# A change to a kernel

A Trainium2 kernel in raw Bass. Each change is traced through the code before it is run; then its result is given, and at the end why.

## The inputs

The reference program's inputs, by name, type and shape:

~~~text
x: float32 [16, 128, 128]
ctx_1024: float32 [16, 77, 128]
mask_Bx1x1xS2_ik0: int32 [16, 1, 1, 77]
L0_xattn_Wq: float32 [128, 128]
L0_xattn_bq: float32 [128]
L0_xattn_Wk: float32 [128, 128]
L0_xattn_bk: float32 [128]
L0_xattn_Wv: float32 [128, 128]
L0_xattn_bv: float32 [128]
L0_xattn_Wo: float32 [128, 128]
L0_xattn_bo: float32 [128]
L0_ffn_centroids: float32 [8, 128]
L0_ffn_ln_g: float32 [8, 128]
L0_ffn_ln_b: float32 [8, 128]
L0_ffn_w1: float32 [8, 512, 128]
L0_ffn_b1: float32 [8, 512]
L0_ffn_w2: float32 [8, 128, 512]
L0_ffn_b2: float32 [8, 128]
L1_xattn_Wq: float32 [128, 128]
L1_xattn_Wk: float32 [128, 128]
L1_xattn_Wv: float32 [128, 128]
L1_xattn_gru_wih: float32 [384, 128]
L1_xattn_gru_whh: float32 [384, 128]
L1_xattn_gru_bih: float32 [384]
L1_xattn_gru_bhh: float32 [384]
L1_xattn_slot_norm_w: float32 [128]
L1_xattn_input_norm_w: float32 [128]
L1_ffn_Wg: float32 [128, 8]
L1_ffn_bg: float32 [8]
L1_ffn_W1: float32 [8, 128, 512]
L1_ffn_b1: float32 [8, 512]
L1_ffn_W2: float32 [8, 512, 128]
L1_ffn_b2: float32 [8, 128]
~~~

## The kernel

This version passes the check below. Parts that the changes do not touch are left out, as marked.

~~~python
from contextlib import ExitStack
import numpy as np
import concourse.bass as bass
from concourse import mybir
F32 = mybir.dt.float32
BF16 = mybir.dt.bfloat16
I32 = mybir.dt.int32
ALU = mybir.AluOpType
ACT = mybir.ActivationFunctionType
X = mybir.AxisListType.X
P = 128
B, S, D = 16, 128, 128
M = 77
H, HD = 16, 8
HV = HD + 1
E, F = 8, 512
FC = F // P
TILES = B * S // P + E - 1
HEAD_GROUPS = ((0, 6), (6, 5), (11, 5))
# ... lines 20 to 32 left out
G = GROUP * S
# ... lines 34 to 36 left out
SLOT_STEPS = ITERS * NG
R_BV, R_BO, R_BG = 0, 128, 256
R_ALL = 264
def need(eng, sem, count):
    if not (isinstance(count, int) and count <= 0):
        eng.wait_ge(sem, count)
def skewed(eng, first, main, last, step):
    lo, hi = main
    for t in range(first, lo):
        step(t, t % 2)
    with eng.Fori(0, (hi - lo) // 2) as i:
        for k in range(2):
            step(i * 2 + (lo + k), (lo + k) % 2)
    for t in range(hi, last + 1):
        step(t, t % 2)
# ... lines 52 to 60 left out
def build(nc, a, out):
    with ExitStack() as ctx:
        def sb(name, shape, dt=F32):
            return ctx.enter_context(nc.sbuf_tensor(name, shape, dt))
        first = ExitStack()
        second = ExitStack()
        def sb1(name, shape, dt=F32):
            return first.enter_context(nc.sbuf_tensor(name, shape, dt))
        def sb2(name, shape, dt=F32):
            return second.enter_context(nc.sbuf_tensor(name, shape, dt))
        def sem(name):
            return ctx.enter_context(nc.semaphore(name))
        bank = [ctx.enter_context(nc.psum_tensor(f"bank{i}", [P, 512], F32)) for i in range(8)]
# ... lines 74 to 78 left out
        gates = sb("gates", [P, 2, E])
        negp = sb("negp", [3, 1])
        ones3 = sb("ones3", [3, P], BF16)
# ... lines 82 to 84 left out
        ctx_ms = sb("ctx_ms", [M, B])
        ctx_ln = sb("ctx_ln", [M, B])
        ctx_r = sb("ctx_r", [M, B])
# ... lines 88 to 94 stand in the diff
        def pair(name, shape, dt=F32):
            return [sb(f"{name}{i}", shape, dt) for i in range(2)]
        xh_all = sb("xh_all", [P, B, D])
        res_all = sb("res_all", [P, B, D])
        aff_all = sb("aff_all", [P, B, E])
# ... lines 100 to 116 left out
        tile_e = sb("tile_e", [P, TILES])
        tile_tab = sb("tile_tab", [P, TILES], I32)
        share = sb("share", [P, B])
# ... lines 120 to 126 stand in the diff
        bias3 = sb("bias3", [3, E * EB], BF16)
        att = pair("att", [M + 1, G])
        ones_f = sb("ones_f", [P, P])
        brz = sb("brz", [P, 2])
        bhn = sb("bhn", [P, 1])
        def pair1(name, shape, dt=F32):
            return [sb1(f"{name}{i}", shape, dt) for i in range(2)]
# ... lines 134 to 146 stand in the diff
        mv = pair1("mv", [P, 2])
        lnv = pair1("lnv", [P, 1])
        rstd = pair1("rstd", [P, 1])
        xn = pair1("xn", [P, D])
        xnT = pair1("xnT", [P, S])
        qT = pair1("qT", [P, S])
        xbo = pair1("xbo", [P, D])
        kblk = pair1("kblk", [P, H, M])
        smax = pair1("smax", [P, H])
        probs = pair1("probs", [P, H, M])
        pT = pair1("pT", [M, 4, S])
        rden = pair1("rden", [P, H])
        o_sb = pair1("o_sb", [P, D])
        oT = pair1("oT", [P, S])
        x1 = pair1("x1", [P, D])
        st1 = pair1("st1", [P, 6])
        mv1 = pair1("mv1", [P, 2])
        lnv1 = pair1("lnv1", [P, 1])
        rstd1 = pair1("rstd1", [P, 1])
        xin = pair1("xin", [P, D])
        st2 = pair1("st2", [P, 6])
        mv2 = pair1("mv2", [P, 2])
        lnv2 = pair1("lnv2", [P, 1])
        rstd2 = pair1("rstd2", [P, 1])
        xinT = pair1("xinT", [P, S])
# ... lines 172 to 174 left out
        tile_rows = sb2("tile_rows", [P, TILES, D])
        xt, xtT, hid, hidT = ([sb2(f"{n}{i}", shape) for i in range(2)] for n, shape in (("xt", [P, D]), ("xtT", [P, P]), ("hid", [P, F]), ("hidT", [P, FC, P])))
# ... lines 177 to 206 left out
        ld_const, ld_rows, ld_x, ld_ctx, ld_w1 = sem("ld_const"), sem("ld_rows"), sem("ld_x"), sem("ld_ctx"), sem("ld_w1")
        ld_ctxT = [sem("ld_ctxT0"), sem("ld_ctxT1")]
        memset_ready = sem("memset_ready")
        mask_ready, neg_ready, kproj, kT_ready, kT_mask = (sem(n) for n in ("mask_ready", "neg_ready", "kproj", "kT_ready", "kT_mask"))
        small_ready, abproj, ab_ready = sem("small_ready"), sem("abproj"), sem("ab_ready")
        ctxsq_ready, ctxms_ready, ctxln_ready, ctxr_ready = (sem(n) for n in ("ctxsq_ready", "ctxms_ready", "ctxln_ready", "ctxr_ready"))
        cproj, v_ready, vw_ready, kq_ready, kqT_done, kqT_ready = (sem(n) for n in ("cproj", "v_ready", "vw_ready", "kq_ready", "kqT_done", "kqT_ready"))
        lnx_st, lnx_mv, lnx_ln, lnx_r, xn_ready = (sem(n) for n in ("lnx_st", "lnx_mv", "lnx_ln", "lnx_r", "xn_ready"))
        xbo_ready, kblk_ready = sem("xbo_ready"), sem("kblk_ready")
        xnT_done, xnT_ready, q_done, q_ready = (sem(n) for n in ("xnT_done", "xnT_ready", "q_done", "q_ready"))
        s_done, max_ready, sub_ready, exp_ready = (sem(n) for n in ("s_done", "max_ready", "sub_ready", "exp_ready"))
        pT_done, pT_ready, pv_done = sem("pT_done"), sem("pT_ready"), sem("pv_done")
        rden_ready, o_ready, oT_done, oT_ready, wo_done = (sem(n) for n in ("rden_ready", "o_ready", "oT_done", "oT_ready", "wo_done"))
        x1_ready, st1_ready, mv1_ready, ln1_ready, r1_ready, xin_ready = (sem(n) for n in ("x1_ready", "st1_ready", "mv1_ready", "ln1_ready", "r1_ready", "xin_ready"))
        st2_ready, mv2_ready, ln2_ready, r2_ready, xh_ready = (sem(n) for n in ("st2_ready", "mv2_ready", "ln2_ready", "r2_ready", "xh_ready"))
        res_ready, xinT_done, xinT_ready, aff_done, aff_ready = (sem(n) for n in ("res_ready", "xinT_done", "xinT_ready", "aff_done", "aff_ready"))
        stored = sem("stored")
        consts2_ready, zeroed = sem("consts2_ready"), sem("zeroed")
# ... lines 225 to 227 left out
                self.scatter0, self.gather0 = 16 * B * l, 16 * GROUP * l
        layers = [Layer(0), Layer(1)]
        (chain, onehot_ready, rank_done, total_done, pos_ready, tab_ready, share_in, share_exp, share_ready,
# ... lines 231 to 237 stand in the diff
        h_ready, sq_ready, ss_done, rs_chain, diag_ready, rb_done, hs_ready = (
            sem(n) for n in ("h_ready", "sq_ready", "ss_done", "rs_chain", "diag_ready", "rb_done", "hs_ready"))
        c_done, cmax_ready, csub_ready, cexp_ready, rsq_ready, crec_ready, att_ready = (
            sem(n) for n in ("c_done", "cmax_ready", "csub_ready", "cexp_ready", "rsq_ready", "crec_ready", "att_ready"))
        asum_done, arec_ready, attn_ready, gh_done, gx_done = (sem(n) for n in ("asum_done", "arec_ready", "attn_ready", "gh_done", "gx_done"))
        hnb_ready, tr_ready, tz_ready, u_ready, un_ready, nn_ready, dd_ready, e_ready = (
            sem(n) for n in ("hnb_ready", "tr_ready", "tz_ready", "u_ready", "un_ready", "nn_ready", "dd_ready", "e_ready"))
        hb_done, x3_chain, gmv3_ready, gln3_ready, gr3_ready, x3_ready, x3T_done, x3T_ready, logit_done, logit_ready = (
            sem(n) for n in ("hb_done", "x3_chain", "gmv3_ready", "gln3_ready", "gr3_ready", "x3_ready", "x3T_done", "x3T_ready", "logit_done", "logit_ready"))
        fin_chain, fin_ready = sem("fin_chain"), sem("fin_ready")
        def route_vector(dve, l):
# ... lines 249 to 256 left out
            if l == 0:
                nc.vector.tensor_scalar(share[:], amax[:], -1.0, None, ALU.mult).then_inc(share_in, 1)
            else:
                nc.vector.tensor_tensor(eg[:], aff_all[:], peak, ALU.subtract).then_inc(share_in, 1)
# ... lines 261 to 290 left out
            nc.vector.reciprocal(share[:], share[:]).then_inc(share_ready, 1)
# ... lines 292 to 318 left out
        def load_experts(sp, l):
            if l:
                sp.wait_ge(down_done, TILES)
            for half in range(2):
                lo, hi = half * E // 2, (half + 1) * E // 2
                sp.dma_start(weights[:, lo:hi, :], a[f"wf{l}"][:, lo:hi, :]).then_inc(weights_loaded, 16)
# ... lines 325 to 327 left out
        def experts_sync(sp, l):
            L = layers[l]
            sp.wait_ge(scattered, L.scatter0 + 16 * B)
            sp.dma_start(tile_rows[:, 0:EARLY, :], span(xs_dram[l], 0, EARLY)).then_inc(tiles_early, 16)
            sp.dma_start(tile_rows[:, EARLY:, :], span(xs_dram[l], EARLY, TILES)).then_inc(tiles_late, 16)
            for lo, hi in STORES:
                sp.wait_ge(y_ready, L.tile0 + hi)
                sp.dma_start(span(ys_dram[l], lo, hi), tile_rows[:, lo:hi, :]).then_inc(y_stored, 16)
        def expert_of(eng, j):
            return eng.value_load(tile_tab[0:1, bass.ds(j, 1)], min_val=0, max_val=E - 1)
        def experts_tensor(pe, l):
            L = layers[l]
            def rows_turn(j, p):
                pe.wait_ge(xt_ready, L.tile0 + (j + 1))
                nc.tensor.transpose(bank[p][:, 0:P], xt[p][:], ident).then_inc(xtT_done, 1)
            def step(j, p):
                fixed = isinstance(j, int)
                if not fixed or j < TILES:
                    e = expert_of(pe, j)
                    pe.wait_ge(xtT_ready, L.tile0 + (j + 1))
# ... lines 348 to 352 left out
                if not fixed or j >= 1:
# ... lines 354 to 357 left out
                    nc.tensor.matmul(y, ones3[:], bias3[:, bass.ds(e * EB + F, D)], start=True, stop=False)
                    for c in range(FC):
                        last = nc.tensor.matmul(y, hidT[1 - p][:, c, :],
                                                weights[:, bass.ds(e, 1), F + c * D:F + (c + 1) * D].rearrange("p o f -> p (o f)"),
                                                start=False, stop=c == FC - 1)
                    last.then_inc(down_done, 1)
                if not fixed or j < TILES:
                    pe.wait_ge(hid_ready, L.tile0 + (j + 1))
                    for c in range(FC):
                        last = nc.tensor.transpose(bank[4 + p][:, c * P:(c + 1) * P], hid[p][:, c * P:(c + 1) * P], ident)
                    last.then_inc(hidT_done, 1)
            pe.wait_ge(weights_loaded, 32 * (l + 1))
            pe.wait_ge(bias_loaded, 48 * (l + 1))
            rows_turn(0, 0)
            skewed(pe, 0, (2, 22), TILES, step)
        def experts_gpsimd(pool, l):
# ... lines 374 to 380 stand in the diff
            skewed(pool, EARLY, (EARLY, 22), TILES - 1, step)
        def experts_scalar(act, l):
            L = layers[l]
            def step(j, p):
                act.wait_ge(up_done, L.tile0 + (j + 1))
                nc.scalar.activation(hid[p][:], bank[2 + p][:], ACT.Silu if l else ACT.Relu).then_inc(hid_ready, 1)
            skewed(act, 0, (2, 22), TILES - 1, step)
        def experts_vector(dve, l):
# ... lines 389 to 399 stand in the diff
                    rows_turned(j + 1, 1 - p)
                if not fixed or j >= 1:
                    dve.wait_ge(down_done, L.tile0 + j)
                    nc.vector.tensor_copy(tile_rows[:, bass.ds(j - 1, 1), :].rearrange("p o d -> p (o d)"), bank[6 + 1 - p][:, 0:D]).then_inc(y_ready, 1)
                if not fixed or j < TILES:
                    dve.wait_ge(hidT_done, L.tile0 + (j + 1))
                    nc.vector.tensor_copy(hidT[p][:].rearrange("p c t -> p (c t)"), bank[4 + p][:]).then_inc(hidT_ready, 1)
# ... lines 407 to 413 stand in the diff
            sp.dma_start(consts[:], a["consts"]).then_inc(ld_const, 16)
            sp.dma_start(vecs[:], a["vecs"]).then_inc(ld_const, 16)
            sp.dma_start(w0[:], a["w0"]).then_inc(ld_const, 16)
            sp.dma_start(ctxT_all[:], a["ctxT_all"]).then_inc(ld_const, 16)
            sp.dma_start(x_all[:, 0:4, :], a["x"][0:4].rearrange("b s d -> s b d")).then_inc(ld_x, 16)
            sp.dma_start(w1[:], a["w1"]).then_inc(ld_w1, 16)
            sp.dma_start(gru[:], a["gru"]).then_inc(ld_w1, 16)
            sp.dma_start(gates[:], a["gates"]).then_inc(ld_w1, 16)
            sp.dma_start(x_all[:, 4:B, :], a["x"][4:B].rearrange("b s d -> s b d")).then_inc(ld_x, 16)
            def load(b, p):
                need(sp, cproj, 2 * (b - 1))
                sp.dma_start(ctxT[p][:], a["ctxT"][b:b + 1] if isinstance(b, int) else a["ctxT"][bass.ds(b, 1)]).then_inc(ld_ctxT[p], 16)
            skewed(sp, 0, (2, B), B - 1, load)
            sp.wait_ge(memset_ready, 9)
            for l in range(2):
                sp.dma_start(xs_dram[l].rearrange("(j p) d -> p j d", p=P), zero[:].unsqueeze(1).broadcast_to([P, TILES, D])).then_inc(zeroed, 16)
# ... lines 430 to 438 left out
        def _(pool):
            nc.gpsimd.memset(v_all[:], 1.0).then_inc(memset_ready, 1)
            nc.gpsimd.memset(ones3[:], 1.0).then_inc(memset_ready, 1)
# ... lines 442 to 444 left out
            nc.gpsimd.memset(ones_f[:], 1.0).then_inc(memset_ready, 1)
            nc.gpsimd.memset(ones_e[:], 1.0).then_inc(memset_ready, 1)
            nc.gpsimd.memset(zero[:], 0.0).then_inc(memset_ready, 1)
# ... lines 448 to 454 stand in the diff
            pool.wait_ge(ld_x, 32)
            def step(b, p):
                need(pool, s_done, 3 * (b - 1))
# ... lines 458 to 463 stand in the diff
                pool.wait_ge(xin_ready, b + 1)
                nc.gpsimd.tensor_tensor(res_all[:, bass.ds(b, 1), :].rearrange("p o d -> p (o d)"), x1[p][:], xin[p][:], ALU.add).then_inc(res_ready, 1)
# ... lines 466 to 474 stand in the diff
            def slot_step(s, g):
                p = g % 2
                pool.wait_ge(nn_ready, s + 1)
                nc.gpsimd.tensor_tensor(dd[p][:], hT[:, g * G:(g + 1) * G], nn[p][:], ALU.subtract).then_inc(dd_ready, 1)
            skewed_groups(pool, 0, (4, 12), SLOT_STEPS - 1, slot_step)
            pool.wait_ge(x3_ready, NG)
            scatter(pool, 1)
            experts_gpsimd(pool, 1)
            gather(pool, 1)
# ... lines 484 to 494 stand in the diff
            nc.scalar.activation(ctx_ln[:], ctx_ms[:], ACT.Ln, scale=1.0 / D, bias=eps_rms[0:M, :]).then_inc(ctxln_ready, 1)
            act.wait_ge(ctxln_ready, 1)
            nc.scalar.activation(ctx_r[:], ctx_ln[:], ACT.Exp, scale=-0.5).then_inc(ctxr_ready, 1)
            act.wait_ge(ctxr_ready, 1)
            def rstd_of(b, mv_ready, mvt, ln_t, ln_sem, r_t, r_sem):
                act.wait_ge(mv_ready, b + 1)
                nc.scalar.activation(ln_t[:], mvt[:, 1:2], ACT.Ln, bias=eps_ln[:]).then_inc(ln_sem, 1)
                act.wait_ge(ln_sem, b + 1)
                nc.scalar.activation(r_t[:], ln_t[:], ACT.Exp, scale=-0.5).then_inc(r_sem, 1)
            def context(b, p):
                act.wait_ge(cproj, 2 * b + 2)
                need(act, kqT_done, b - 1)
                nc.scalar.activation(kq[p][:], bank[2 + p][0:M, 0:D], ACT.Copy, scale=ctx_r[:, bass.ds(b, 1)]).then_inc(kq_ready, 1)
                nc.scalar.activation(vw_all[:, bass.ds(b, 1), :].rearrange("p o d -> p (o d)"), bank[2 + p][0:M, D:], ACT.Copy,
                                     scale=ctx_r[:, bass.ds(b, 1)]).then_inc(vw_ready, 1)
# ... lines 510 to 516 stand in the diff
                    act.wait_ge(xnT_done, t + 2)
                    nc.scalar.copy(xnT[1 - p][:], bank[6][:, 0:P]).then_inc(xnT_ready, 1)
                for q in range(4):
                    if not fixed or 0 <= t - 1 < B:
                        n = (t - 1) * 4 + q
                        act.wait_ge(pT_done, n + 1)
                        need(act, pv_done, n - 1)
                        nc.scalar.copy(pT[q % 2][:], bank[3 + q % 2][0:M, :].rearrange("m (i s) -> m i s", i=4)).then_inc(pT_ready, 1)
                    if q == 1 and (not fixed or 0 <= t + 1 < B):
                        act.wait_ge(q_done, t + 2)
                        need(act, s_done, 3 * t)
                        nc.scalar.activation(qT[1 - p][:], bank[6][:, P:2 * P], ACT.Identity, scale=HD ** -0.5, bias=bq[:]).then_inc(q_ready, 1)
# ... lines 529 to 542 stand in the diff
                act.wait_ge(mv_sem, g + 1)
                nc.scalar.activation(gln[:], gmv[:, :, 1:2].rearrange("p b o -> p (b o)"), ACT.Ln, bias=eps_ln[:]).then_inc(ln_sem, 1)
                act.wait_ge(ln_sem, g + 1)
                nc.scalar.activation(gr[:], gln[:], ACT.Exp, scale=-0.5).then_inc(r_sem, 1)
# ... lines 547 to 550 left out
            def slot_step(s, g):
                fixed = isinstance(s, int)
# ... lines 553 to 571 left out
            for g in range(NG):
                group_rstd(g, gmv3_ready, gln3_ready, gr3_ready)
                act.wait_ge(x3T_done, g + 1)
                nc.scalar.copy(x3T[g % 2][:], bank[4 + g][:]).then_inc(x3T_ready, 1)
# ... lines 576 to 578 left out
        def _(dve):
            dve.wait_ge(ld_ctx, 32)
# ... lines 581 to 584 left out
            nc.vector.tensor_scalar(neg3[:], mask_f[0:3, :], 0.0, negp[:], ALU.is_equal, ALU.mult).then_inc(neg_ready, 1)
            nc.vector.tensor_scalar(bq[:], vecs[:, V_BQ:V_BQ + 1], HD ** -0.5, None, ALU.mult).then_inc(small_ready, 1)
            nc.vector.tensor_copy(upper[:], consts[:, C_UPPER:C_UPPER + P]).then_inc(consts2_ready, 1)
            nc.vector.tensor_tensor(brz[:], vecs[:, V_BIH:V_BIH + 2], vecs[:, V_BHH:V_BHH + 2], ALU.add).then_inc(consts2_ready, 1)
            nc.vector.tensor_scalar(bhn[:], vecs[:, V_BHH + 2:V_BHH + 3], 0.5, None, ALU.mult).then_inc(consts2_ready, 1)
            dve.wait_ge(consts2_ready, 3)
            nc.vector.tensor_scalar(brz[:], brz[:], 0.5, None, ALU.mult).then_inc(consts2_ready, 1)
            nc.vector.tensor_scalar(wslot[:], vecs[:, V_WSLOT:V_WSLOT + 1], D ** -0.5, None, ALU.mult).then_inc(small_ready, 1)
            for c in range(3):
                lo, hi = c * 512, min((c + 1) * 512, B * M)
                dve.wait_ge(kproj, c + 1)
# ... lines 596 to 602 stand in the diff
            def context(b, p):
                dve.wait_ge(cproj, 2 * b + 1)
                if isinstance(b, int) and b == 0:
                    dve.wait_ge(memset_ready, 9)
                nc.vector.tensor_tensor(
                    v_all[:, bass.ds(b, 1), :].rearrange("m o (h c) -> m (o h) c", c=HV)[:, :, 0:HD],
                    bank[p][0:M, 0:D].rearrange("m (h c) -> m h c", c=HD),
                    rows[0:M, R_BV:R_BV + D].rearrange("m (h c) -> m h c", c=HD), ALU.add).then_inc(v_ready, 1)
                dve.wait_ge(kqT_done, b + 1)
                nc.vector.tensor_scalar(kq_all[:, bass.ds(b, 1), :].rearrange("p o m -> p (o m)"), bank[4 + p][:, 0:M], wslot[:], None,
                                        ALU.mult).then_inc(kqT_ready, 1)
            dve.wait_ge(small_ready, 2)
            dve.wait_ge(ld_bias, 32)
            left = bias_in
            for k in range(3):
                nc.vector.tensor_copy(bias_part[:, :, k, :], left[:]).then_inc(bias_split, 1)
                if k < 2:
                    dve.wait_ge(bias_split, k + 1)
                    nc.vector.tensor_tensor(bias_left[:], left[:], bias_part[:, :, k, :], ALU.subtract).then_inc(bias_chain, 1)
                    dve.wait_ge(bias_chain, k + 1)
# ... lines 623 to 684 stand in the diff
            def group_norm(g, src, chain, base_count, mv_sem, r_sem, dst, dst_sem):
                for i in range(GROUP):
                    nc.vector.bn_stats(gst[:, i, :], src[:, i, :]).then_inc(chain, 1)
                dve.wait_ge(chain, base_count + GROUP)
                for i in range(GROUP):
                    last = nc.vector.bn_aggr(gmv[:, i, :], gst[:, i, :])
                last.then_inc(mv_sem, 1)
                dve.wait_ge(mv_sem, g + 1)
                nc.vector.tensor_tensor(dst, src, gmv[:, :, 0:1].broadcast_to([P, GROUP, D]), ALU.subtract).then_inc(chain, 1)
                dve.wait_ge(chain, base_count + GROUP + 1)
                dve.wait_ge(r_sem, g + 1)
                nc.vector.tensor_tensor(dst, dst, gr[:].unsqueeze(2).broadcast_to([P, GROUP, D]), ALU.mult).then_inc(dst_sem, 1)
            for g in range(NG):
# ... lines 698 to 701 left out
                nc.vector.tensor_tensor(f_all[:, gb, :], f_all[:, gb, :], share[:, gb].unsqueeze(2).broadcast_to([P, GROUP, D]), ALU.mult).then_inc(x2_chain, 1)
                dve.wait_ge(x2_chain, K * g + 1)
                dve.wait_ge(res_ready, B)
                nc.vector.tensor_tensor(x2_all[:, gb, :], f_all[:, gb, :], res_all[:, gb, :], ALU.add).then_inc(x2_chain, 1)
# ... lines 706 to 713 left out
            def slot_step(s, g):
                fixed = isinstance(s, int)
                p = g % 2
                now = not fixed or 0 <= s < SLOT_STEPS
                before = not fixed or 0 <= s - 1 < SLOT_STEPS
                after = not fixed or s + 1 < SLOT_STEPS
                g0 = (g - 1) % NG
                h0 = hT[:, g0 * G:(g0 + 1) * G]
                if before:
                    dve.wait_ge(asum_done, s)
                    nc.vector.reciprocal(arec[1 - p][:], bank[3][0:M, :]).then_inc(arec_ready, 1)
                    dve.wait_ge(arec_ready, s)
                    nc.vector.tensor_tensor(attn[1 - p][:], att[1 - p][0:M, :], arec[1 - p][:], ALU.mult).then_inc(attn_ready, 1)
                if now:
                    dve.wait_ge(rb_done, s + 1)
                    nc.vector.tensor_tensor(hs[p][:], hT[:, g * G:(g + 1) * G], bank[1][:], ALU.mult).then_inc(hs_ready, 1)
                    dve.wait_ge(c_done, s + 1)
                    sc = bank[2][0:M, :].rearrange("m (b s) -> m b s", s=S)
                    nc.vector.tensor_reduce(cmax[p][:], sc, X, ALU.max).then_inc(cmax_ready, 1)
                    dve.wait_ge(cmax_ready, s + 1)
                    nc.vector.tensor_tensor(ex[p][:], sc, cmax[p][:].unsqueeze(2).broadcast_to([M, GROUP, S]), ALU.subtract).then_inc(csub_ready, 1)
                if after:
# ... lines 736 to 739 left out
                    nc.vector.tensor_scalar(ms[q][:], bank[0][:, 0:GROUP], 1.0 / D, RMS_EPS, ALU.mult, ALU.add).then_inc(rs_chain, 1)
# ... lines 741 to 794 left out
            for g in range(NG):
# ... lines 796 to 798 left out
                nc.vector.tensor_tensor(f_all[:, gb, :], f_all[:, gb, :], share[:, gb].unsqueeze(2).broadcast_to([P, GROUP, D]), ALU.mult).then_inc(fin_chain, 1)
                dve.wait_ge(fin_chain, g + 1)
                nc.vector.tensor_tensor(f_all[:, gb, :], f_all[:, gb, :], x2_all[:, gb, :], ALU.add).then_inc(fin_ready, 1)
        @block.tensor
        def _(pe):
            pe.wait_ge(ld_const, 64)
            for c in range(3):
                lo, hi = c * 512, min((c + 1) * 512, B * M)
                nc.tensor.matmul(bank[5 + c][:, 0:hi - lo], w0[:, 1, :], ctxT_all[:, lo:hi], start=True, stop=True).then_inc(kproj, 1)
# ... lines 808 to 811 left out
            def project(b, p):
                pe.wait_ge(ld_ctxT[p], (b - p) * 8 + 16)
                need(pe, v_ready, b - 1)
                nc.tensor.matmul(bank[p][0:M, 0:D], ctxT[p][:], w0[:, 2, :], start=True, stop=True).then_inc(cproj, 1)
                need(pe, vw_ready, b - 1)
                nc.tensor.matmul(bank[2 + p][0:M, :], ctxT[p][:], ab[:], start=True, stop=True).then_inc(cproj, 1)
            def turn(b, p):
                pe.wait_ge(kq_ready, b + 1)
                need(pe, kqT_ready, b - 1)
                nc.tensor.transpose(bank[4 + p][:, 0:M], kq[p][:], ident[0:M, 0:M]).then_inc(kqT_done, 1)
# ... lines 822 to 832 left out
            def p_turn(b, par, q):
                n = b * 4 + q
                need(pe, pT_ready, n - 1)
                for i in range(4):
                    last = nc.tensor.transpose(bank[3 + q % 2][0:M, i * S:(i + 1) * S], probs[par][:, 4 * q + i, :], ident)
                last.then_inc(pT_done, 1)
            def p_value(b, q):
                n = b * 4 + q
                pe.wait_ge(pT_ready, n + 1)
                if q == 0:
                    need(pe, o_ready, b)
                for i in range(4):
                    h = 4 * q + i
                    last = nc.tensor.matmul(bank[5][:, h * HV:(h + 1) * HV], pT[q % 2][:, i, :],
                                            v_all[:, bass.ds(b, 1), h * HV:(h + 1) * HV].rearrange("m o c -> m (o c)"), start=True, stop=True)
                last.then_inc(pv_done, 1)
            def step(t, p):
                fixed = isinstance(t, int)
# ... lines 851 to 898 stand in the diff
            pe.wait_ge(pos_ready, 1)
            experts_tensor(pe, 0)
            pe.wait_ge(y_ready, TILES)
            for g in range(NG):
                pe.wait_ge(gx_ready, g + 1)
                for i in range(GROUP):
                    last = nc.tensor.transpose(bank[4 + g][:, i * P:(i + 1) * P], gx[g % 2][:, i, :], ident)
                last.then_inc(gT_done, 1)
            def slot_step(s, g):
                fixed = isinstance(s, int)
                p = g % 2
                now = not fixed or 0 <= s < SLOT_STEPS
                before = not fixed or 0 <= s - 1 < SLOT_STEPS
                after = not fixed or s + 1 < SLOT_STEPS
# ... lines 913 to 920 left out
                if before:
                    h0 = hT[:, g0 * G:(g0 + 1) * G]
# ... lines 923 to 926 left out
                    nc.tensor.matmul(bank[6][:], gru[:, 1, 2 * D:], h0, start=True, stop=True).then_inc(gh_done, 1)
# ... lines 928 to 977 left out
def kernel(**inputs):
# ... lines 979 to 982 left out
    packed = {
# ... lines 984 to 988 left out
        "ctxT_all": i["ctx_1024"].transpose(2, 0, 1).reshape(D, B * M),
        "mask": i["mask_Bx1x1xS2_ik0"].reshape(1, B * M),
        "vecs": np.concatenate([col(i[n]) for n in (
            "L0_xattn_bq", "L0_xattn_bk", "L1_xattn_input_norm_w", "L1_xattn_slot_norm_w", "L1_xattn_gru_bih", "L1_xattn_gru_bhh")], axis=1),
        "rows": np.concatenate([i["L0_xattn_bv"], i["L0_xattn_bo"], i["L1_ffn_bg"]])[None],
        "w0": np.stack([i[f"L0_xattn_W{n}"] for n in "qkvo"], axis=1),
        "w1": np.stack([i[f"L1_xattn_W{n}"] for n in "qkv"], axis=1),
        "gru": np.stack([i["L1_xattn_gru_wih"].T, i["L1_xattn_gru_whh"].T], axis=1),
        "gates": np.stack([i["L0_ffn_centroids"].T, i["L1_ffn_Wg"]], axis=1),
    }
    def experts(up, down):
        return np.concatenate([up.transpose(1, 0, 2), down.reshape(E, FC, P, D).transpose(2, 0, 1, 3).reshape(P, E, FC * D)], axis=2)
    def biases(b1, b2):
        return np.concatenate([b1, b2], axis=1).reshape(BIAS_ROWS, P)
    packed |= {
# ... lines 1004 to 1010 stand in the diff
    for name, v in packed.items():
        v = np.ascontiguousarray(v)
        arrays[f"in_{name}"] = v
# ... lines 1014 to 1018 left out
~~~

## The check

Each version is built for the chip and then run in the instruction-level simulator with its race detector on. The run must end, and the outputs must be finite and agree with the reference within bounds. A version can fail by a data race, a semaphore race, a deadlock, NaN or inf, wrong values, a read of memory that it has not written, or a refusal by the build. The simulator fills memory that was never written with NaN and refuses most reads of bytes that still belong to an earlier tile.

## Change 1, to the kernel above

~~~diff
--- before.py
+++ after.py
@@ -88,7 +88,7 @@
         wslot = sb("wslot", [P, 1])
         bq = sb("bq", [P, 1])
         eps_ln = sb("eps_ln", [P, 1])
-        hold = sb("hold", [1, 1])
+        hold = sb("hold", [1, 3])
         eps_rms = sb("eps_rms", [P, 1])
         ident = consts[:, C_IDENT:C_IDENT + P]
         headmask = consts[:, C_HEAD:C_HEAD + H]
@@ -120,7 +120,7 @@
         eg = sb("eg", [P, B, E])
         zero = sb("zero", [P, D])
         weights = sb("weights", [P, E, W_ALL])
-        ln_gb = sb("ln_gb", [P, 2, E])
+        ln_gb = sb("ln_gb", [P, 2, E, D])
         bias_in = sb("bias_in", [BIAS_ROWS, 2, P])
         bias_left = sb("bias_left", [BIAS_ROWS, 2, P])
         bias_part = sb("bias_part", [BIAS_ROWS, 2, 3, P], BF16)
@@ -134,13 +134,12 @@
         x_all = sb1("x_all", [P, B, D])
         v_all = sb1("v_all", [M, B, H * HV])
         w0 = sb1("w0", [P, 4, D])
-        ctx_all = sb1("ctx_all", [M, B, D])
+        ctx_all, ctx_sq = res_all[0:M], xh_all[0:M]
         ctxT_all = sb1("ctxT_all", [P, B * M])
         mask_i = sb1("mask_i", [P, B * M], I32)
         mask_f = sb1("mask_f", [P, B * M])
         neg3 = sb1("neg3", [3, B * M], BF16)
         kT_all = sb1("kT_all", [P, B * M])
-        ctx_sq = sb1("ctx_sq", [M, B, D])
         ctxT = pair1("ctxT", [P, M])
         kq = pair1("kq", [M, D])
         st = pair1("st", [P, 6])
@@ -231,7 +230,7 @@
          scattered, xtT_done, xtT_ready, up_done, hid_ready, hidT_done, hidT_ready, down_done, y_ready) = (sem(n) for n in (
              "chain", "onehot_ready", "rank_done", "total_done", "pos_ready", "tab_ready", "share_in", "share_exp", "share_ready",
              "scattered", "xtT_done", "xtT_ready", "up_done", "hid_ready", "hidT_done", "hidT_ready", "down_done", "y_ready"))
-        tiles_early, tiles_late, xt_ready, y_stored, weights_loaded = sem("tiles_early"), sem("tiles_late"), sem("xt_ready"), sem("y_stored"), sem("weights_loaded")
+        tiles_early, tiles_late, xg_ready, xt_ready, y_stored, weights_loaded = sem("tiles_early"), sem("tiles_late"), sem("xg_ready"), sem("xt_ready"), sem("y_stored"), sem("weights_loaded")
         ld_bias, bias_split, bias_chain, bias_loaded = (sem(n) for n in ("ld_bias", "bias_split", "bias_chain", "bias_loaded"))
         gathered = [sem(f"gathered{g}") for g in range(NG)]
         x2_chain, gmv_ready, gln_ready, gr_ready, gx_ready, gT_done = (sem(n) for n in ("x2_chain", "gmv_ready", "gln_ready", "gr_ready", "gx_ready", "gT_done"))
@@ -374,7 +373,16 @@
             L = layers[l]
             def step(j, p):
                 need(pool, xtT_done, L.tile0 + (j - 1))
-                nc.gpsimd.tensor_copy(xt[p][:], tile_rows[:, bass.ds(j, 1), :].rearrange("p o d -> p (o d)")).then_inc(xt_ready, 1)
+                src = tile_rows[:, bass.ds(j, 1), :].rearrange("p o d -> p (o d)")
+                if l == 0:
+                    e = expert_of(pool, j)
+                    nc.gpsimd.tensor_tensor(xt[p][:], src, ln_gb[:, 0, bass.ds(e, 1), :].rearrange("p o d -> p (o d)"), ALU.mult).then_inc(xg_ready, 1)
+                    pool.wait_ge(xg_ready, j + 1)
+                    nc.gpsimd.tensor_tensor(xt[p][:], xt[p][:], ln_gb[:, 1, bass.ds(e, 1), :].rearrange("p o d -> p (o d)"), ALU.add).then_inc(xt_ready, 1)
+                else:
+                    nc.gpsimd.tensor_copy(xt[p][:], src).then_inc(xt_ready, 1)
+            if l == 0:
+                pool.wait_ge(ld_bias, 32)
             pool.wait_ge(tiles_early, 16 * (l + 1))
             skewed(pool, 0, (2, EARLY), EARLY - 1, step)
             pool.wait_ge(tiles_late, 16 * (l + 1))
@@ -389,11 +397,7 @@
             L = layers[l]
             def rows_turned(j, p):
                 dve.wait_ge(xtT_done, L.tile0 + (j + 1))
-                if l == 0:
-                    e = expert_of(dve, j)
-                    nc.vector.tensor_scalar(xtT[p][:], bank[p][:, 0:P], ln_gb[:, 0, bass.ds(e, 1)], ln_gb[:, 1, bass.ds(e, 1)], ALU.mult, ALU.add).then_inc(xtT_ready, 1)
-                else:
-                    nc.vector.tensor_copy(xtT[p][:], bank[p][:, 0:P]).then_inc(xtT_ready, 1)
+                nc.vector.tensor_copy(xtT[p][:], bank[p][:, 0:P]).then_inc(xtT_ready, 1)
             def step(j, p):
                 fixed = isinstance(j, int)
                 if not fixed or j + 1 < TILES:
@@ -407,7 +411,7 @@
             rows_turned(0, 0)
             skewed(dve, 0, (2, 22), TILES, step)
         SLOT_MAIN = (2, 10)
-        MAIN = (4, 14)
+        MAIN = (4, 12)
         block = ctx.enter_context(nc.Block())
         @block.sync
         def _(sp):
@@ -448,7 +452,7 @@
             nc.gpsimd.memset(att[0][:], ATT_EPS)
             nc.gpsimd.memset(att[1][:], ATT_EPS).then_inc(memset_ready, 1)
             pool.wait_ge(ld_ctx, 32)
-            nc.gpsimd.tensor_tensor(ctx_sq[:], ctx_all[:], ctx_all[:], ALU.mult).then_inc(ctxsq_ready, 1)
+            nc.gpsimd.tensor_tensor(ctx_sq, ctx_all, ctx_all, ALU.mult).then_inc(ctxsq_ready, 1)
             pool.wait_ge(kT_ready, 3)
             pool.wait_ge(ld_const, 64)
             pool.wait_ge(ld_rows, 32)
@@ -458,6 +462,7 @@
                 nc.gpsimd.tensor_tensor(
                     kblk[p][:], kT_all[:, bass.ds(b * M, M)].unsqueeze(1).broadcast_to([P, H, M]),
                     headmask.unsqueeze(2).broadcast_to([P, H, M]), ALU.mult).then_inc(kblk_ready, 1)
+            def with_bias(b, p):
                 need(pool, x1_ready, b - 1)
                 nc.gpsimd.tensor_tensor(xbo[p][:], x_all[:, bass.ds(b, 1), :].rearrange("p o d -> p (o d)"), rows[:, R_BO:R_BO + D], ALU.add).then_inc(xbo_ready, 1)
             def residual(b, p):
@@ -466,9 +471,11 @@
             def both(t, p):
                 if not isinstance(t, int) or t + 1 < B:
                     step(t + 1, 1 - p)
-                if not isinstance(t, int) or 0 <= t - 2:
-                    residual(t - 2, p)
-            skewed(pool, -1, MAIN, B + 1, both)
+                if not isinstance(t, int) or 0 <= t - 3 < B:
+                    residual(t - 3, 1 - p)
+                if not isinstance(t, int) or 0 <= t - 1 < B:
+                    with_bias(t - 1, 1 - p)
+            skewed(pool, -1, MAIN, B + 2, both)
             scatter(pool, 0)
             experts_gpsimd(pool, 0)
             gather(pool, 0)
@@ -484,11 +491,11 @@
         @block.scalar
         def _(act):
             act.dma_start(mask_i[:], a["mask"].partition_broadcast(P)).then_inc(ld_ctx, 16)
-            act.dma_start(ctx_all[:], a["ctx"].rearrange("b m d -> m b d")).then_inc(ld_ctx, 16)
+            act.dma_start(ctx_all, a["ctx"].rearrange("b m d -> m b d")).then_inc(ld_ctx, 16)
             act.dma_start(rows[:], a["rows"].partition_broadcast(P)).then_inc(ld_rows, 16)
             act.dma_start(negp[:], a["negp"]).then_inc(ld_rows, 16)
             act.dma_start(bias_in[:], a["biases"]).then_inc(ld_bias, 16)
-            act.dma_start(ln_gb[:], a["ln_gb"]).then_inc(ld_bias, 16)
+            act.dma_start(ln_gb[:], a["ln_gb"].partition_broadcast(P)).then_inc(ld_bias, 16)
             act.preload_act_table_set("natural_log_exp_and_others")
             act.wait_ge(memset_ready, 9)
             act.wait_ge(ctxms_ready, 1)
@@ -510,7 +517,12 @@
             skewed(act, 0, (2, B), B - 1, context)
             def step(t, p):
                 fixed = isinstance(t, int)
-                if not fixed or t - 2 >= 0:
+                if not fixed or 0 <= t - 4:
+                    act.wait_ge(xinT_done, t - 3)
+                    nc.scalar.copy(xinT[p][:], bank[7][:, 2 * P:3 * P]).then_inc(xinT_ready, 1)
+                    act.wait_ge(aff_done, t - 3)
+                    nc.scalar.copy(aff_all[:, bass.ds(t - 4, 1), :].rearrange("p o e -> p (o e)"), bank[7][:, 3 * P:3 * P + E]).then_inc(aff_ready, 1)
+                if not fixed or 0 <= t - 2 < B:
                     act.wait_ge(oT_done, t - 1)
                     nc.scalar.copy(oT[p][:], bank[7][:, 0:P]).then_inc(oT_ready, 1)
                 if not fixed or 0 <= t + 1 < B:
@@ -529,14 +541,13 @@
                 if not fixed or 0 <= t < B:
                     act.wait_ge(sub_ready, 3 * t + 3)
                     nc.scalar.activation(probs[p][:], probs[p][:], ACT.Exp).then_inc(exp_ready, 1)
-                if not fixed or t + 2 < B:
-                    rstd_of(t + 2, lnx_mv, mv[p], lnv[p], lnx_ln, rstd[p], lnx_r)
-                if not fixed or t - 2 >= 0:
+                if not fixed or 0 <= t - 2 < B:
                     rstd_of(t - 2, mv1_ready, mv1[p], lnv1[p], ln1_ready, rstd1[p], r1_ready)
-                    rstd_of(t - 2, mv2_ready, mv2[p], lnv2[p], ln2_ready, rstd2[p], r2_ready)
-                    act.wait_ge(xinT_done, t - 1)
-                    nc.scalar.copy(xinT[p][:], bank[7][:, 2 * P:3 * P]).then_inc(xinT_ready, 1)
-            skewed(act, -2, MAIN, B + 1, step)
+                if not fixed or 0 <= t - 3 < B:
+                    rstd_of(t - 3, mv2_ready, mv2[1 - p], lnv2[1 - p], ln2_ready, rstd2[1 - p], r2_ready)
+                if not fixed or t + 3 < B:
+                    rstd_of(t + 3, lnx_mv, mv[1 - p], lnv[1 - p], lnx_ln, rstd[1 - p], lnx_r)
+            skewed(act, -3, MAIN, B + 3, step)
             route_scalar(act, 0)
             experts_scalar(act, 0)
             def group_rstd(g, mv_sem, ln_sem, r_sem):
@@ -596,7 +607,7 @@
                 nc.vector.scalar_tensor_tensor(kT_all[:, lo:hi], bank[5 + c][:, 0:hi - lo], vecs[:, V_BK:V_BK + 1], mask_f[:, lo:hi],
                                                ALU.add, ALU.mult).then_inc(kT_ready, 1)
             dve.wait_ge(ctxsq_ready, 1)
-            nc.vector.tensor_reduce(ctx_ms[:], ctx_sq[:], X, ALU.add).then_inc(ctxms_ready, 1)
+            nc.vector.tensor_reduce(ctx_ms[:], ctx_sq, X, ALU.add).then_inc(ctxms_ready, 1)
             dve.wait_ge(abproj, 2)
             nc.vector.tensor_scalar(ab[:, 0:D], bank[0][:, 0:D], vecs[:, V_WIN:V_WIN + 1], None, ALU.mult).then_inc(ab_ready, 1)
             nc.vector.tensor_scalar(ab[:, D:], bank[1][:, 0:GATES], vecs[:, V_WIN:V_WIN + 1], None, ALU.mult).then_inc(ab_ready, 1)
@@ -623,62 +634,78 @@
                     left = bias_left
             dve.wait_ge(ld_x, 32)
             skewed(dve, 0, (2, B), B - 1, context)
-            def stats(b, src, st_t, st_sem, mv_t, mv_sem):
-                nc.vector.bn_stats(st_t[:], src).then_inc(st_sem, 1)
-                dve.wait_ge(st_sem, b + 1)
-                nc.vector.memset(hold[:], 0.0)
-                nc.vector.bn_aggr(mv_t[:], st_t[:]).then_inc(mv_sem, 1)
+            def normalise(dst, src, mv_t, r_t, ready):
+                nc.vector.tensor_scalar(dst, src, mv_t[:, 0:1], r_t[:], ALU.subtract, ALU.mult).then_inc(ready, 1)
+            def row(t, b):
+                return t[:, bass.ds(b, 1), :].rearrange("p o d -> p (o d)")
             def step(t, p):
                 fixed = isinstance(t, int)
+                if not fixed or t + 3 < B:
+                    nc.vector.bn_stats(st[1 - p][:], row(x_all, t + 3)).then_inc(lnx_st, 1)
+                if not fixed or 0 <= t - 2 < B:
+                    b = t - 2
+                    acc = bank[5][:, 0:H * HV].rearrange("p (h c) -> p h c", c=HV)
+                    dve.wait_ge(pv_done, 4 * b + 4)
+                    nc.vector.reciprocal(rden[p][:], acc[:, :, HD:HV].rearrange("p h c -> p (h c)")).then_inc(rden_ready, 1)
+                if not fixed or t + 3 < B:
+                    dve.wait_ge(lnx_st, t + 4)
+                    nc.vector.memset(hold[:, 0:1], 0.0)
+                    nc.vector.bn_aggr(mv[1 - p][:], st[1 - p][:]).then_inc(lnx_mv, 1)
+                if not fixed or 0 <= t - 2 < B:
+                    dve.wait_ge(rden_ready, b + 1)
+                    need(dve, oT_done, b - 1)
+                    nc.vector.tensor_tensor(o_sb[p][:].rearrange("p (h c) -> p h c", c=HD), acc[:, :, 0:HD],
+                                            rden[p][:].unsqueeze(2).broadcast_to([P, H, HD]), ALU.mult).then_inc(o_ready, 1)
+                if not fixed or 0 <= t - 4:
+                    dve.wait_ge(r2_ready, t - 3)
+                    normalise(row(xh_all, t - 4), xin[p][:], mv2[p], rstd2[p], xh_ready)
+                if not fixed or 0 <= t + 2 < B:
+                    dve.wait_ge(lnx_r, t + 3)
+                    need(dve, xnT_done, t + 1)
+                    normalise(xn[p][:], row(x_all, t + 2), mv[p], rstd[p], xn_ready)
                 if not fixed or 0 <= t < B:
-                    for g, (h0, n) in enumerate(HEAD_GROUPS):
-                        src = bank[g][:, 0:n * M].rearrange("p (h m) -> p h m", m=M)
+                    def scores(g):
+                        h0, n = HEAD_GROUPS[g]
+                        return bank[g][:, 0:n * M].rearrange("p (h m) -> p h m", m=M), smax[p][:, h0:h0 + n], probs[p][:, h0:h0 + n, :], n
+                    def largest(g):
+                        src, top, _, n = scores(g)
                         dve.wait_ge(s_done, 3 * t + g + 1)
-                        nc.vector.tensor_reduce(smax[p][:, h0:h0 + n], src, X, ALU.max).then_inc(max_ready, 1)
+                        nc.vector.tensor_reduce(top, src, X, ALU.max).then_inc(max_ready, 1)
+                    def less(g):
+                        src, top, dst, n = scores(g)
                         dve.wait_ge(max_ready, 3 * t + g + 1)
                         need(dve, pT_done, 4 * (t - 1))
-                        nc.vector.tensor_tensor(probs[p][:, h0:h0 + n, :], src, smax[p][:, h0:h0 + n].unsqueeze(2).broadcast_to([P, n, M]),
-                                                ALU.subtract).then_inc(sub_ready, 1)
-                if not fixed or t + 2 < B:
-                    b = t + 2
-                    stats(b, x_all[:, bass.ds(b, 1), :].rearrange("p o d -> p (o d)"), st[p], lnx_st, mv[p], lnx_mv)
-                if not fixed or t - 2 >= 0:
+                        nc.vector.tensor_tensor(dst, src, top.unsqueeze(2).broadcast_to([P, n, M]), ALU.subtract).then_inc(sub_ready, 1)
+                    largest(0)
+                    less(0)
+                    largest(1)
+                    less(1)
+                    largest(2)
+                    less(2)
+                if not fixed or 0 <= t - 2 < B:
                     b = t - 2
                     dve.wait_ge(wo_done, b + 1)
                     dve.wait_ge(xbo_ready, b + 1)
                     need(dve, res_ready, b - 1)
                     nc.vector.tensor_tensor(x1[p][:], bank[7][:, P:2 * P], xbo[p][:], ALU.add).then_inc(x1_ready, 1)
-                    dve.wait_ge(x1_ready, b + 1)
-                    stats(b, x1[p][:], st1[p], st1_ready, mv1[p], mv1_ready)
-                if not fixed or t + 2 < B:
-                    b = t + 2
-                    dve.wait_ge(lnx_r, b + 1)
-                    need(dve, xnT_done, b - 1)
-                    nc.vector.tensor_scalar(xn[p][:], x_all[:, bass.ds(b, 1), :].rearrange("p o d -> p (o d)"), mv[p][:, 0:1], rstd[p][:],
-                                            ALU.subtract, ALU.mult).then_inc(xn_ready, 1)
-                if not fixed or t - 2 >= 0:
-                    b = t - 2
-                    dve.wait_ge(r1_ready, b + 1)
-                    nc.vector.tensor_scalar(xin[p][:], x1[p][:], mv1[p][:, 0:1], rstd1[p][:], ALU.subtract, ALU.mult).then_inc(xin_ready, 1)
-                    dve.wait_ge(xin_ready, b + 1)
-                    stats(b, xin[p][:], st2[p], st2_ready, mv2[p], mv2_ready)
-                    dve.wait_ge(r2_ready, b + 1)
-                    nc.vector.tensor_scalar(xh_all[:, bass.ds(b, 1), :].rearrange("p o d -> p (o d)"), xin[p][:], mv2[p][:, 0:1], rstd2[p][:],
-                                            ALU.subtract, ALU.mult).then_inc(xh_ready, 1)
-                if not fixed or 0 <= t - 1 < B:
-                    b = t - 1
-                    acc = bank[5][:, 0:H * HV].rearrange("p (h c) -> p h c", c=HV)
-                    dve.wait_ge(pv_done, 4 * b + 4)
-                    nc.vector.reciprocal(rden[1 - p][:], acc[:, :, HD:HV].rearrange("p h c -> p (h c)")).then_inc(rden_ready, 1)
-                    dve.wait_ge(rden_ready, b + 1)
-                    need(dve, oT_done, b - 1)
-                    nc.vector.tensor_tensor(o_sb[1 - p][:].rearrange("p (h c) -> p h c", c=HD), acc[:, :, 0:HD],
-                                            rden[1 - p][:].unsqueeze(2).broadcast_to([P, H, HD]), ALU.mult).then_inc(o_ready, 1)
-                if not fixed or t - 2 >= 0:
-                    b = t - 2
-                    dve.wait_ge(aff_done, b + 1)
-                    nc.vector.tensor_copy(aff_all[:, bass.ds(b, 1), :].rearrange("p o e -> p (o e)"), bank[7][:, 3 * P:3 * P + E]).then_inc(aff_ready, 1)
-            skewed(dve, -2, MAIN, B + 1, step)
+                if not fixed or 0 <= t - 3 < B:
+                    dve.wait_ge(r1_ready, t - 2)
+                    normalise(xin[1 - p][:], x1[1 - p][:], mv1[1 - p], rstd1[1 - p], xin_ready)
+                if not fixed or 0 <= t - 2 < B:
+                    dve.wait_ge(x1_ready, t - 1)
+                    nc.vector.bn_stats(st1[p][:], x1[p][:]).then_inc(st1_ready, 1)
+                if not fixed or 0 <= t - 3 < B:
+                    dve.wait_ge(xin_ready, t - 2)
+                    nc.vector.bn_stats(st2[1 - p][:], xin[1 - p][:]).then_inc(st2_ready, 1)
+                if not fixed or 0 <= t - 2 < B:
+                    dve.wait_ge(st1_ready, t - 1)
+                    nc.vector.memset(hold[:, 1:2], 0.0)
+                    nc.vector.bn_aggr(mv1[p][:], st1[p][:]).then_inc(mv1_ready, 1)
+                if not fixed or 0 <= t - 3 < B:
+                    dve.wait_ge(st2_ready, t - 2)
+                    nc.vector.memset(hold[:, 2:3], 0.0)
+                    nc.vector.bn_aggr(mv2[1 - p][:], st2[1 - p][:]).then_inc(mv2_ready, 1)
+            skewed(dve, -3, MAIN, B + 3, step)
             dve.wait_ge(aff_ready, B)
             route_vector(dve, 0)
             experts_vector(dve, 0)
@@ -851,48 +878,60 @@
                 now = not fixed or 0 <= t < B
                 before = not fixed or 0 <= t - 1 < B
                 after = not fixed or 0 <= t + 1 < B
-                old = not fixed or t - 2 >= 0
+                old = not fixed or 0 <= t - 2 < B
+                oldest = not fixed or 0 <= t - 4
+                def scores(g):
+                    h0, n = HEAD_GROUPS[g]
+                    need(pe, sub_ready, 3 * (t - 1) + g + 1)
+                    dst = bank[g][:, 0:n * M]
+                    nc.tensor.matmul(dst, qT[p][:], kblk[p][:, h0:h0 + n, :].rearrange("p h m -> p (h m)"), start=True, stop=False)
+                    nc.tensor.matmul(dst.rearrange("p (h m) -> p h m", m=M), ones3[:], neg3[:, bass.ds(t * M, M)].unsqueeze(1).broadcast_to([3, n, M]),
+                                     start=False, stop=True).then_inc(s_done, 1)
                 if now:
                     pe.wait_ge(q_ready, t + 1)
                     pe.wait_ge(kblk_ready, t + 1)
-                    for g, (h0, n) in enumerate(HEAD_GROUPS):
-                        need(pe, sub_ready, 3 * (t - 1) + g + 1)
-                        dst = bank[g][:, 0:n * M]
-                        nc.tensor.matmul(dst, qT[p][:], kblk[p][:, h0:h0 + n, :].rearrange("p h m -> p (h m)"), start=True, stop=False)
-                        nc.tensor.matmul(dst.rearrange("p (h m) -> p h m", m=M), ones3[:], neg3[:, bass.ds(t * M, M)].unsqueeze(1).broadcast_to([3, n, M]),
-                                         start=False, stop=True).then_inc(s_done, 1)
-                if old:
-                    pe.wait_ge(o_ready, t - 1)
-                    need(pe, aff_ready, t - 2)
-                    nc.tensor.transpose(bank[7][:, 0:P], o_sb[p][:], ident).then_inc(oT_done, 1)
+                    scores(0)
+                if oldest:
+                    pe.wait_ge(xin_ready, t - 3)
+                    pe.wait_ge(x1_ready, min(t - 2, B) if fixed else t - 2)
+                    if fixed and not old:
+                        need(pe, aff_ready, t - 4)
+                    nc.tensor.transpose(bank[7][:, 2 * P:3 * P], xin[p][:], ident).then_inc(xinT_done, 1)
+                if now:
+                    scores(1)
+                if oldest:
+                    pe.wait_ge(xinT_ready, t - 3)
+                    nc.tensor.matmul(bank[7][:, 3 * P:3 * P + E], xinT[p][:], gates[:, 0, :], start=True, stop=True).then_inc(aff_done, 1)
+                if now:
+                    scores(2)
                 if after:
                     pe.wait_ge(xn_ready, t + 2)
                     need(pe, q_ready, t + 1)
                     nc.tensor.transpose(bank[6][:, 0:P], xn[1 - p][:], ident).then_inc(xnT_done, 1)
+                if old:
+                    pe.wait_ge(o_ready, t - 1)
+                    need(pe, aff_ready, t - 3)
+                    if not oldest:
+                        need(pe, x1_ready, t - 2)
+                    nc.tensor.transpose(bank[7][:, 0:P], o_sb[p][:], ident).then_inc(oT_done, 1)
                 if before:
                     pe.wait_ge(exp_ready, t)
                     p_turn(t - 1, 1 - p, 0)
                     p_turn(t - 1, 1 - p, 1)
+                if after:
+                    pe.wait_ge(xnT_ready, t + 2)
+                    nc.tensor.matmul(bank[6][:, P:2 * P], w0[:, 0, :], xnT[1 - p][:], start=True, stop=True).then_inc(q_done, 1)
                 if old:
                     pe.wait_ge(oT_ready, t - 1)
                     nc.tensor.matmul(bank[7][:, P:2 * P], oT[p][:], w0[:, 3, :], start=True, stop=True).then_inc(wo_done, 1)
                 if before:
                     p_value(t - 1, 0)
-                if after:
-                    pe.wait_ge(xnT_ready, t + 2)
-                    nc.tensor.matmul(bank[6][:, P:2 * P], w0[:, 0, :], xnT[1 - p][:], start=True, stop=True).then_inc(q_done, 1)
-                if before:
                     p_turn(t - 1, 1 - p, 2)
                     p_value(t - 1, 1)
                     p_turn(t - 1, 1 - p, 3)
                     p_value(t - 1, 2)
                     p_value(t - 1, 3)
-                if old:
-                    pe.wait_ge(xin_ready, t - 1)
-                    nc.tensor.transpose(bank[7][:, 2 * P:3 * P], xin[p][:], ident).then_inc(xinT_done, 1)
-                    pe.wait_ge(xinT_ready, t - 1)
-                    nc.tensor.matmul(bank[7][:, 3 * P:3 * P + E], xinT[p][:], gates[:, 0, :], start=True, stop=True).then_inc(aff_done, 1)
-            skewed(pe, -1, MAIN, B + 1, step)
+            skewed(pe, -1, MAIN, B + 3, step)
             pe.wait_ge(memset_ready, 9)
             pe.wait_ge(consts2_ready, 4)
             route_tensor(pe, 0)
@@ -1004,7 +1043,7 @@
         "wf0": experts(i["L0_ffn_w1"].transpose(0, 2, 1), i["L0_ffn_w2"].transpose(0, 2, 1)),
         "wf1": experts(i["L1_ffn_W1"], i["L1_ffn_W2"]),
         "biases": np.stack([biases(i["L0_ffn_b1"], i["L0_ffn_b2"]), biases(i["L1_ffn_b1"], i["L1_ffn_b2"])], axis=1),
-        "ln_gb": np.stack([i["L0_ffn_ln_g"].T, i["L0_ffn_ln_b"].T], axis=1),
+        "ln_gb": np.stack([i["L0_ffn_ln_g"], i["L0_ffn_ln_b"]]).reshape(1, 2 * E * D),
     }
     nc = bacc.Bacc("TRN2", target_bir_lowering=False, num_devices=1)
     arrays, handles = {}, {}
~~~

### Trace

1. Hunks in order.
- `hold` grows to three columns.
- `ln_gb` grows to [P,2,E,D], 8 KiB per partition.
- `ctx_all` and `ctx_sq` become views of `res_all` and `xh_all`.
- New semaphore `xg_ready`.
- GpSimd applies gain and bias to `xt`, reading `tile_tab` and `ln_gb` and waiting on `ld_bias`.
- VectorE `rows_turned` becomes a copy from `bank[p]`.
- `MAIN` becomes (4,12).
- The `ctx_sq` product takes the views.
- GpSimd: `with_bias(t-1)`, `residual(t-3)`, last step 18.
- ScalarE DMAs: `ctx_all`, broadcast `ln_gb`.
- ScalarE step: bank 7 copies of row t-4, `rstd_of` for rows t-2, t-3, t+3, steps -3..19.
- The `ctx_ms` reduce takes the view.
- VectorE step reordered, steps -3..19.
- TensorE step reordered, banks 0-2, 6, 7, steps -1..19.
- Host packing of `ln_gb` as [1,2048].

2. Loop range. The loop runs t=4..11 with every guard true. Rows touched span t-4=0 to t+3=14, all inside 0..15. Parities match: rows t±3 and t-1 use `1 - p`, rows t±2 and t-4 use `p`.

3. Aliases. `ctx_all` is written by the ScalarE DMA, and GpSimd waits `ld_ctx` 32. Can `residual` overwrite it too early? It waits `xin_ready`, which VectorE raises after `dve.wait_ge(ctxsq_ready, 1)`. `xh_all` row 0 is written after `r2_ready` 1, and ScalarE raises that after `act.wait_ge(ctxms_ready, 1)`, so the reduce has finished. Both orders hold.

4. Space. Phase one changes by +8 KiB −16 KiB. Phase two gains 8 KiB, but its allocations are left out, so no total can be formed.

5. Deadlock, trip t=6.
- VectorE waits `pv_done` 20 (TensorE step 5), `r2_ready` 3 and `lnx_r` 9 (ScalarE step 5), then raises `o_ready` 5 before any score wait.
- TensorE: `q_ready` 7 (ScalarE step 5), `kblk_ready` 7 (GpSimd step 5), `xin_ready` 3, `x1_ready` 4 and `xn_ready` 8 (all VectorE step 5).
- `xinT_ready` 3 and `aff_ready` 3 come from the first lines of ScalarE step 6.
- ScalarE then consumes oT, xnT, pT0, pT1, q, pT2, pT3. TensorE produces xnT before oT and blocks on neither copy until after `p_turn` 1.
- VectorE's `xbo_ready` 5 and `res_ready` 3 come from GpSimd step 5.
- GpSimd step 6 issues `kblk` before it waits `xin_ready` 4.

Every wait points to an earlier step or an earlier position. In the tail, `min(t - 2, B)` caps `x1_ready` at 16 for t=19, which step 17 reaches. `aff_ready` reaches 16 at ScalarE step 19. No cycle forms.

6. Bank 7. The Trainium skill, PSUM — Partial Sum Buffer, says two engines in one bank and quadrant collide even on disjoint columns, so the whole chain must be serial. At t=6:
- The xinT transpose waits `x1_ready` 4 (VectorE's read of row 3). TensorE step 5 already waited `aff_ready` 2 and `oT_ready` 4.
- ScalarE's copy waits `xinT_done` 3. The gate matmul waits `xinT_ready` 3. The aff copy waits `aff_done` 3.
- The oT transpose waits `aff_ready` 3, its copy `oT_done` 5, the Wo matmul `oT_ready` 5, and VectorE `wo_done` 5.

At t=3 there is no `oldest`, and `need(pe, x1_ready, t - 2)` gives 1. At t=18 and 19, `fixed and not old` waits `aff_ready` 14 and 15. After the loop `dve.wait_ge(aff_ready, B)` remains. Each handover has its wait.

7. Other banks. Banks 0-2 keep the `sub_ready` and `s_done` waits, and each start/stop pair stays adjacent. Bank 6 is ordered by `q_ready` t+1, then `xnT_done`, `xnT_ready`, `q_done`. For bank 5, `p_value` with q=0 waits `o_ready` b, and VectorE waits `pv_done` 4b+4.

8. `xin` now lives longer. Is row 13 in `xin[1]` overwritten by row 15 at VectorE step 18 before its readers finish?
- TensorE transposes row 13 in step 17. VectorE step 17 waits `wo_done` 16, raised later in that TensorE step. The Trainium skill, TensorE: Matmul & The Clock Gate, states that matmuls complete in program order.
- GpSimd's `residual(13)` raises `res_ready` 14, which is `need(dve, res_ready, b - 1)` with b=15.
- VectorE's own normalise of row 13 in step 17 precedes `x1_ready` 16, which it waits on in that step.

The middle trips have the same form, so the slot is free in time.

9. Statistics buffers.
- `mv[1 - p]` for row t+3 replaces row t+1. ScalarE's read is covered by `lnx_r` t+2 in step t-1. VectorE's own read is followed by a later `bn_stats` whose `lnx_st` t+4 it waits on.
- `mv1` and `mv2` are guarded likewise by `r1_ready`/`st1_ready` and `r2_ready`/`st2_ready`.
- ScalarE rewrites `rstd*` only after the matching `mv*_ready`.
- These own-engine write-after-read orders rest on a wait for a later VectorE instruction's completion; the PSUM page states that queue is strict FIFO. Each read-after-write has a wait that covers it.
- The memsets of `hold[:, 1:2]` and `hold[:, 2:3]` have no such wait between them but touch different columns. Each column's next memset follows a newer `st` wait.

10. Remaining pairs. `xn[p]` row t+2 waits `xnT_done` t+1 (row t). `o_sb` waits `oT_done` b-1, `probs` waits `pT_done` 4(t-1), and `xbo` waits `x1_ready` b-1. `x1` waits `res_ready` b-1. `xinT[p]` is rewritten after `xinT_done`, which follows row t-6's gate matmul on TensorE. All match the two-slot distance.

11. Expert stage.
- All GpSimd operands are in SBUF. `xg_ready` counts only layer 0, so `j + 1` is right for j=0..22, and it orders the multiply before the add.
- `ld_bias` 32 is the full count of its two DMAs.
- Values: the old code scaled the transposed tile by g[d,e]; the new code scales xt[token,d] by g[e,d] broadcast over partitions. The packing order (2,E,D) matches the tile. The DMA moves 2048 elements per partition on both sides.
- Is `tile_tab` written before GpSimd loads it? The writer and `scatter` are left out. The printed lines show the load after `scatter(pool, 0)` and `tiles_early`, which SyncE issues after `scattered`. TensorE's printed waits before its first load include `pos_ready`, the weight and bias loads, and GpSimd's `xt_ready`. No `tab_ready` wait is printed, so this check stays open.

12. Weighing. No certain fault appears in the printed lines. The riskiest printed access is the overwrite of `xin[1]` at step 18, closed by `wo_done` 16 and `res_ready` 14; next is bank 7's tail, closed by `need(pe, aff_ready, t - 4)`. What stays open is GpSimd's `tile_tab` order and the phase-two space, both in omitted lines. The version is expected to pass.

Verdict before the run: it passes the check (chance of passing: 72 in 100).

### Result

The version passed the check.

## Why change 1 passed

A near version failed with a data race:

~~~text
PsumBankConflict: PSUM bank conflict (core 0): Activation READ(bank7) and the earlier PE WRITE(bank7) both use PSUM bank 7, partitions 0-31, and nothing orders them: the earlier instruction is PE instruction #756 and engine Activation is only synchronized with PE instructions through #755.
Prior Instruction I-4131 :  PE Matmult wait:S[x1_ready]>=16 out=[dt.float32@bank7_set+256:[[512, 128], [1, 128]]] in=[dt.float32@consts_set:[[712, 128], [1, 128]], dt.float32@xin1_set:[[128, 128], [1, 128]]] start_tensor_calc=True stop_tensor_calc=True is_transpose=True tile_size=(128, 128) tile_position=(0, 0)  update:S[xinT_done]++1
[cut]
~~~

From that version to this one:

~~~diff
--- before.py
+++ after.py
@@ -895,4 +895,6 @@
                     pe.wait_ge(xin_ready, t - 3)
                     pe.wait_ge(x1_ready, min(t - 2, B) if fixed else t - 2)
+                    if fixed and not old:
+                        need(pe, aff_ready, t - 4)
                     nc.tensor.transpose(bank[7][:, 2 * P:3 * P], xin[p][:], ident).then_inc(xinT_done, 1)
                 if now:
@@ -910,4 +912,6 @@
                     pe.wait_ge(o_ready, t - 1)
                     need(pe, aff_ready, t - 3)
+                    if not oldest:
+                        need(pe, x1_ready, t - 2)
                     nc.tensor.transpose(bank[7][:, 0:P], o_sb[p][:], ident).then_inc(oT_done, 1)
                 if before:
~~~

Bank 7 is the weakest place: TensorE writes four column ranges of it while ScalarE and VectorE read them. The Trainium skill, PSUM — Partial Sum Buffer, states that two engines in one bank and quadrant collide even on disjoint columns, so every handover needs a wait.

In the middle trips the xinT transpose of step t waits `x1_ready` t-2. VectorE raises that after `wo_done`, whose matmul follows the oT transpose and its `need(pe, aff_ready, t - 3)` of step t-1, so ScalarE's previous `aff_all` copy is finished.

The tail loses this chain. Step 18 has `old` false and issues no oT transpose. At step 19 the cap `min(t - 2, B)` asks for `x1_ready` 16 again, and `xin_ready` 16 comes from VectorE, which does not follow ScalarE's step 18 copy of row 14.

The near version's message shows that gap: the prior instruction waits `x1_ready`>=16 and transposes `xin1` to `bank7_set+256`, which is row 15 at t=19. The Activation read is not named; the code leaves only the `aff_all` copy of row 14. TensorE's `xinT_ready` 15 wait already covers row 14's `xinT` copy, its `oT_ready` 16 wait covers row 15's oT copy, and row 15's `xinT` and `aff_all` copies come after ScalarE's wait on `xinT_done` 16, which this transpose raises. The line `need(pe, aff_ready, t - 4)` under `if fixed and not old` waits for 15 there and orders the pair.

On a chip. No chip run of this version is shown, and a pass in the simulator leaves that open.

The trace in hindsight. The forecast was right. Step 6 decided it: it walked bank 7 through the tail and found `aff_ready` 14 and 15 at t=18 and 19, the wait whose absence the near run exposes; only t=19 needs it, since step 17 already waited for 14. Step 5 misorders one line: VectorE raises `o_ready` 5 before it waits on `r2_ready` 3 and `lnx_r` 9, not after, which leaves its conclusion standing. Steps 4 and 11 rested on left-out lines (phase-two allocations, the writer of `tile_tab`, `scatter`) and were left open; the pass settles both for the build and the simulator: the grown `ln_gb` fits, and GpSimd's `tile_tab` load drew no race report.

To carry over. When a hand-pipelined loop is reskewed so that stages sharing a PSUM bank end at different steps, walk the prologue and tail steps one by one: a wait that orders the bank through another stage vanishes where that stage's guard is false.
